# A change to a kernel

A Trainium2 kernel in Tile. Each change is traced through the code before it is run; then its result is given, and at the end why.

## The inputs

From the reference program:

~~~python
kernel_name = 'mk_gnn_resnorm_d1_gnn_r8_7450f4'
_drawn_inputs = setup_inputs
def setup_inputs(seed: int=0):
    np.random.seed(seed)
    _w = jnp.asarray
    def _rec_inputs():
        import jax
        import jax.numpy as jnp
        _gk = jax.random.key(seed)
        x = -0.0002117 + 1 * jax.random.normal(jax.random.fold_in(_gk, 1), (12500, 256), jnp.float32)
        src = jax.random.randint(jax.random.fold_in(_gk, 2), (200000,), 0, 12500, jnp.int32)
        dst = jnp.minimum((12500 * jax.random.uniform(jax.random.fold_in(_gk, 3), (200000,)) ** 2.0).astype(jnp.int32), 99999)
        _o = jnp.argsort(dst, stable=True)
        src = src[_o]
        dst = dst[_o]
        return (x, src, dst)
    x, src, dst = _rec_inputs()
    def _L0_gnn_setup():
        import jax, jax.numpy as jnp
        import numpy as np
        N_NODES = 12500
        N_EDGES = 200000
        D_FEAT = 256
        HIDDEN = 256
        OUT = 256
        def _glorot(key, shape):
            fan_in, fan_out = shape
            lim = np.sqrt(6.0 / (fan_in + fan_out))
            return jax.random.uniform(key, shape, jnp.float32, -lim, lim)
        def _sage_conv(x, src, dst, W_l, b_l, W_r):
            msgs = x[src]
            agg = jax.ops.segment_sum(msgs, dst, num_segments=N_NODES)
            deg = jax.ops.segment_sum(jnp.ones((src.shape[0],), x.dtype), dst, num_segments=N_NODES)
            mean = agg / jnp.maximum(deg, 1.0)[:, None]
            return mean @ W_l + b_l + x @ W_r
        key = jax.random.key(seed)
        ks = jax.random.split(key, 8)
        x = jax.random.normal(ks[0], (N_NODES, D_FEAT), jnp.float32)
        edge_index = jax.random.randint(ks[1], (2, N_EDGES), 0, N_NODES, jnp.int64)
        return {'x': x, 'edge_index': edge_index, 'W1_l': _glorot(ks[2], (D_FEAT, HIDDEN)), 'b1': jnp.zeros((HIDDEN,), jnp.float32), 'W1_r': _glorot(ks[3], (D_FEAT, HIDDEN)), 'W2_l': _glorot(ks[4], (HIDDEN, HIDDEN)), 'b2': jnp.zeros((HIDDEN,), jnp.float32), 'W2_r': _glorot(ks[5], (HIDDEN, HIDDEN)), 'W3': _glorot(ks[6], (HIDDEN, OUT)), 'b3': jnp.zeros((OUT,), jnp.float32)}
    _L0_gnn_all = _L0_gnn_setup()
    _L0_gnn_in = {k: v for k, v in _L0_gnn_all.items() if k in ('W1_l', 'b1', 'W1_r', 'W2_l', 'b2', 'W2_r', 'W3', 'b3')}
    del _L0_gnn_all
    return {'x': x, 'src': src, 'dst': dst, 'L0_gnn_W1_l': _L0_gnn_in['W1_l'], 'L0_gnn_b1': _L0_gnn_in['b1'], 'L0_gnn_W1_r': _L0_gnn_in['W1_r'], 'L0_gnn_W2_l': _L0_gnn_in['W2_l'], 'L0_gnn_b2': _L0_gnn_in['b2'], 'L0_gnn_W2_r': _L0_gnn_in['W2_r'], 'L0_gnn_W3': _L0_gnn_in['W3'], 'L0_gnn_b3': _L0_gnn_in['b3']}
def setup_inputs(seed=0):
    import zlib
    import numpy as np
    out = dict(_drawn_inputs(seed))
    spreads = {'L0_gnn_b1': (0.0, 0.1), 'L0_gnn_b2': (0.0, 0.1), 'L0_gnn_b3': (0.0, 0.1)}
    factors = {}
    for name, (base, spread) in spreads.items():
        noise = np.random.default_rng([zlib.crc32(name.encode()), seed]).standard_normal(out[name].shape)
        drawn = base * np.exp(spread * noise) if base else spread * noise
        out[name] = jnp.asarray(drawn.astype(out[name].dtype))
    for name, factor in factors.items():
        out[name] = (out[name] * factor).astype(out[name].dtype)
    return out
~~~

## The kernel

This version passes the check below. Parts that the changes do not touch are left out, as marked.

~~~python
from contextlib import ExitStack
from itertools import chain, islice
import concourse.bass as bass
import concourse.tile as tile
from concourse import mybir
from concourse._compat import with_exitstack
F32 = mybir.dt.float32
F32R = mybir.dt.float32r
F16 = mybir.dt.float16
BF16 = mybir.dt.bfloat16
I32 = mybir.dt.int32
U16 = mybir.dt.uint16
U8 = mybir.dt.uint8
AF = mybir.ActivationFunctionType
OP = mybir.AluOpType
PSUM = bass.MemoryType.PSUM
DRAM = bass.MemoryType.DRAM
DVE = mybir.EngineType.DVE
# ... lines 19 to 21 left out
IN_ORDER = mybir.DependencyInfo(mybir.DependencyClass.NoSync, mybir.DependencyReason.DATA)
LANDED = mybir.DependencyInfo(mybir.DependencyClass.Sync, mybir.DependencyReason.DATA)
P = 128
LN_EPS = 1e-5
def kernel_body(tc, x, src, dst, w1l, b1, w1r, w2l, b2, w2r, w3, b3, out):
    args = (x, src, dst, w1l, b1, w1r, w2l, b2, w2r, w3, b3, out)
    with tc.tile_pool(name="flag", bufs=1) as pool:
# ... lines 29 to 52 left out
):
# ... lines 54 to 56 left out
    NB = -(-N // P)
    NC = D // P
    FIELDS, DIGIT = 4, 4
    NP = -(-NB // FIELDS)
    G, W = 4, 32
    NT = -(-E // P)
# ... lines 63 to 68 left out
    assert D % P == 0 and E % 2 == 0 and G * W == P and NB % 2 == 0
    def slack(t):
        return [by for since, by in SLACKS if since <= t][-1]
# ... lines 72 to 76 left out
    COUNTED = [(0, 512), (512, 1024), (1024, 1536), (1536, 2048), (2048, 2560)]
    HOT1, HOT2, N1 = 2560, 2560, 5
    NCG = len(COUNTED)
    def before_node(n, step):
        return max(t for t in range(0, NT, step) if t == 0 or at_most(t) < n)
    lows = [before_node(n0, G) for n0, _ in COUNTED]
    highs = [min(t for t in range(0, NT, G) if at_least(t) >= n1) for _, n1 in COUNTED]
    FROM1, FROM2 = before_node(HOT1, 2 * G), before_node(HOT2, 2 * G)
    NONE1, NONE2 = before_node(HOT1, G), before_node(HOT2, G)
    HT = highs[-1]
    HC = -(-HT // P)
    FIRST = P
    ROOMS = [5, 5, 7, 7] + [5] * 5 + [7] * 5 + [9] * 5 + [10] * 4
    WIDEST = max(ROOMS)
    assert HT <= 32 * len(ROOMS) and lows[1] >= FIRST
    def room(t):
        return ROOMS[t // 32]
    C0 = FROM1 // P
    MIXED2 = (FROM2, FROM2 + -(-(highs[-1] - FROM2) // (2 * G)) * 2 * G)
# ... lines 96 to 99 left out
    assert MIXED2[1] <= PAIRS
    LAST, SOON = 2, 4 * G
    LATE0 = (NB - LAST) * P
    assert FROM2 + SOON <= MIXED2[1] and groups[first2 + 1] == (FROM2 + 2 * G, 2)
# ... lines 104 to 108 left out
    h2_d = dram.tile([P, NB, 2, D], F32, name="h2_d")
    xw_d = dram.tile([P, NB, D], F32, name="xw_d")
    CW = DN + WIDEST
    count_d = dram.tile([P, NP, DN], U16, name="count_d")
    counted_only = ExitStack()
    ctx.enter_context(counted_only)
    count_tables = counted_only.enter_context(tc.tile_pool(name="count_tables", bufs=1, side="right"))
    src_t = consts.tile([P, (CH - C0) * P], I32, name="src_t")
    lo_t = consts.tile([P, (CH - C0) * P], BF16, name="lo_t")
    lo_t2 = consts.tile([P, MIXED2[1] - MIXED2[0]], BF16, name="lo_t2")
    lo2 = consts.tile([P, len(groups)], F32, name="lo2")
# ... lines 120 to 134 stand in the diff
    lanes_4 = count_tables.tile([P, P, G], BF16, name="lanes_4")
# ... lines 136 to 142 stand in the diff
    found = consts.tile([P, 2 * FIELDS], F32, name="found")
    hist = consts.tile([P, HC, WIDEST], BF16, name="hist")
    start = consts.tile([P, HC], F32, name="start")
    TESTS = 16
    bad = consts.tile([P, TESTS], F32, name="bad")
    nc.vector.memset(bad, 0.0)
    n_tests = 0
    def test(p=P, p0=0):
        nonlocal n_tests
        n_tests += 1
        assert n_tests <= TESTS
        return bad[p0:p0 + p, n_tests - 1:n_tests]
    early = ctx.enter_context(tc.tile_pool(name="early", bufs=1))
    chosen_pool = ctx.enter_context(tc.tile_pool(name="chosen", bufs=1))
# ... lines 157 to 165 left out
    offs, at = [], 0
    for g, n in enumerate(tiles_of):
        if g == N1:
            at = 0
        offs.append(spare[32:33, at:at + n].bitcast(I32) if g < N1 else lists[32:33, at:at + n])
        at += n
    assert sum(tiles_of[:N1]) <= RN + P
# ... lines 173 to 179 left out
    class Values:
        def __init__(self, row, i0, engine, top):
            self.row, self.i0, self.engine, self.top, self.have = row, i0, engine, top, {}
        def at(self, i):
            if i not in self.have:
                a = i - self.i0
                n = min(REGS, self.row.shape[1] - a)
                _, v = nc.values_load_multi_w_load_instructions(
                    self.row[0:1, a:a + n], engines=[self.engine], min_val=0, max_val=self.top,
                    skip_runtime_bounds_check_because="it is clamped where it is made")
                self.have = {i + k: v[k] for k in range(n)}
            return self.have[i]
    def select(g, r, second):
        t0, n = groups[g]
        lo, since = (lo_t2, MIXED2[0]) if second and t0 < MIXED2[1] else (lo_t, C0 * P)
        if second and t0 < FROM2 + SOON:
            lo, since = soon_lo, FROM2
        a = t0 - since + r
        one = chosen_pool.tile([P, G, W], F32, name="one", bufs=AHEAD + 2)
        nc.vector.tensor_tensor(
            one, lo[:, a:a + n * (G - 1) + 1:n].unsqueeze(2).to_broadcast([P, G, W]),
            lane_b[:, :W].unsqueeze(1).to_broadcast([P, G, W]), op=OP.is_equal)
# ... lines 202 to 209 left out
    AHEAD = 2
    class Gathers:
# ... lines 212 to 221 left out
        def step(self):
            before = self.last
# ... lines 224 to 226 left out
        def gathered(self, i):
            (gr, r), g = self.rounds[i], got[i % NGOT]
            t0, n = groups[gr]
            landing, at = [], {}
# ... lines 231 to 244 left out
            one, two = self.chosen.pop(i)
            if r == 0 and self.second:
                if self.halves is None:
# ... lines 248 to 252 left out
            if self.second and t0 < FROM2 + SOON and r == n - 1:
                for i in range(LAST):
                    for k in range(n):
                        for j in reversed(range(G)):
                            t = t0 + j * n + k
                            if t in self.some:
                                nc.tensor.matmul(part_ps[j * W:(j + 1) * W, :width], lhsT=missed[t][:, i],
                                                 rhs=last_h[i], start=False, stop=False)
            for j in reversed(range(G)):
                row = at.get(j, max(at))
                strip = nc.tensor.matmul(part_ps[j * W:(j + 1) * W, :width], lhsT=one[:, j],
                                         rhs=g[:, row, DW - width:], start=r == 0, stop=r == n - 1)
                for name in landing:
                    tc.add_manual_dep(strip.ins, name, LANDED, reason="rows of the other strips")
                landing = []
            strips.append(strip.ins.name)
# ... lines 269 to 271 left out
            nc.scalar.copy(some[:, :width], part_ps[:, :width])
            return gr, some, two
        def summed(self, gr, some, two, done):
# ... lines 275 to 279 left out
            n0 = self.at.at(gr)
            own = sums[:, :, bass.ds(n0, P)]
            if self.width > D:
                heads = [t.bitcast(BF16).rearrange("p (n h) -> p n h", h=2)[:, :, 1] for t in (some[:, :P], two)]
                nc.tensor.matmul(sum_ps[:, NC], lhsT=heads[0], rhs=heads[1], start=True, stop=True)
                deg = degs[:, bass.ds(n0, P)]
                adds.append(nc.vector.tensor_add(deg, deg, sum_ps[0:1, NC]).ins)
            assert min(at_most(groups[gr][0]), N) + P <= P * (
                RB + min(b for b in range(self.hot // P, NB + 1) if b not in done))
            adds.append(nc.vector.tensor_add(own, own, sum_ps[:, :NC]).ins)
    zero = consts.tile([P, 1], F32, name="zero")
    zeros = zero.unsqueeze(2).to_broadcast([P, NC, P])
    eps = consts.tile([P, 1], F32, name="eps")
    keep = ctx.enter_context(tc.tile_pool(name="keep", bufs=1))
    split = keep.tile([P, 2, 2, D], F32, name="split")
    assert NP * CW % 2 == 0 and len(COUNTED) == 5
    counts_flat = [keep.tile([P, 2 * NP * CW], U16, name=f"counts{i}") for i in range(2)]
    counts = [t[:, i * NP * CW:(i + 1) * NP * CW].rearrange("p (b d) -> p b d", b=NP)
              for t in counts_flat for i in range(2)]
    HELD = [counts[3], counts[2], counts[1], counts[0], counts[0]]
    EARLY_SPLITS = (5, 5, 5, 5)
# ... lines 301 to 307 stand in the diff
    dense_pool = ctx.enter_context(tc.tile_pool(name="dense_ps", bufs=1, space=PSUM))
    block_pool = None
    MOST, MOST_LATE = 4, 4
    HALF = {3: {1: 0, 2: 1}, 6: {1: 0, 2: 0, 3: 1, 4: 1, 5: 0}}
    GAP = {3: {1: 2, 2: 1}, 6: {1: 2, 2: 1, 3: 4, 4: 3, 5: 1}}
    SUMS = {3: 2, 6: 3}
    HELD_UP = {3: (2,), 6: (2, 3, 5)}
    BESIDE = 0.92
    ROUND, GROUP, DEGREE = (0.73, 0.24, 0.0), (0.46, 0.64, 0.37), (0.15, 0.23, 0.0)
    upto = {}
    given, out_of = set(), []
    load = [0.0, 0.0, 0.0]
    def layer(gathers, block, n_pieces, dense, room_for, left, late=iter(())):
# ... lines 321 to 334 left out
        def begin():
# ... lines 336 to 340 left out
            if waiting:
                b, *of = waiting.pop(0)
            elif tail and early < min(begun + 2, NB):
                b, of, early = early, [], early + 1
            else:
                return
            p = block(b, *of)
            next(p)
            queue.append([b, p, n_pieces - 1, turn + 1])
# ... lines 350 to 370 left out
        def summed(before):
# ... lines 372 to 376 left out
            while begun < left_after(before[0]):
                upto[begun] = len(adds)
                if begun >= early:
                    waiting.append((begun,))
# ... lines 381 to 400 left out
        for i in range(i0, n - left):
            before = gathers.step()
# ... lines 403 to 413 left out
        for i in range(n - left, n + 1):
            settled_before = set(upto)
            if i < n - 3:
                before = gathers.step()
# ... lines 418 to 441 left out
    def opened(words):
# ... lines 443 to 448 left out
        shift, word = words
# ... lines 450 to 455 left out
    def freed(load, n):
        if len(used) >= n and used[-n] < len(strips):
            tc.add_manual_dep(load.ins, strips[used[-n]], LANDED, reason="products done")
    PAIRS_IN, WIDE = 3, 4
    def loaded(b, back, table):
# ... lines 461 to 463 left out
        if table is h2_d:
            tc.add_manual_dep(load.ins, rows_after, LANDED, reason="the first layer's last gathers")
        return rows
    AHEAD_OF = set()
    def splitting():
# ... lines 469 to 503 left out
        ps, last = None, None
        for i in range(len(order)):
# ... lines 506 to 508 left out
            for v in range(2):
                x_t = transposed(raw[i][:, v, 1], turned(), "own_t")
                yield COST_TURN
                if last:
                    yield multiplied(*last)
                last = i, v, x_t
        yield multiplied(*last)
    def held(g):
        t = None
        def of(b):
# ... lines 519 to 523 left out
        return of
    def widened(b, counted, seen):
        wide = wide_pool.tile([P, DN], F32, name="wide", bufs=WIDE)
        if seen is None:
            nc.scalar.copy(wide.bitcast(F32R), counted)
# ... lines 529 to 532 left out
    def products(n0, counts_of, table, into, seen=None):
        ps = [pool.tile([P, DN], F32, name=name)
              for pool, name in ((dense_pool, "dense_ps"), (beside_pool, "beside_ps"))]
        rows, wide = {}, {}
        for b in range(0, NB, 2):
# ... lines 538 to 543 left out
            for u in (b, b + 1):
# ... lines 545 to 549 left out
                used.append(len(strips))
                yield COST_PRODUCT
        assert all(b in given for b in out_of)
        out_of[:] = range(n0 // P, (n0 + DN) // P)
        for i, t in enumerate(into):
            for c in range(NC):
                nc.scalar.copy(t[:, c], ps[c][:, i * 256:(i + 1) * 256])
            for j in range(256 // P):
                yield n0 // P + i * (256 // P) + j, t[:, :, j * P:(j + 1) * P]
    def count(g, to):
        lo_g = lows[g]
        off_near = Values(offs[g], lo_g, DVE, NEAR - room(FIRST - 1))
        off_act = Values(offs[g], lo_g, ACT, COUNTED[g][1] - COUNTED[g][0])
        n_pick = 0
        ahead, made, copies = {}, {}, []
        if lo_g < FIRST:
# ... lines 566 to 619 stand in the diff
                    yield 0.0, 0.0, 0.6
    def degrees(blocks):
        ps = beside_pool.tile([P, DN], F32, name="beside_ps")
        for b in range(blocks):
            n0 = b * P
            chunks = [c for c in range(HC) if at_most((c + 1) * P) + WIDEST > n0 and at_least(c * P) <= n0 + P]
            for c in chunks:
                begins = work.tile([P, P + WIDEST], BF16, name="begins")
                nc.vector.tensor_scalar(begins, steps[:, :P + WIDEST], start[:, c:c + 1], float(WIDEST - n0),
                                        op0=OP.subtract, op1=OP.is_equal)
                for k in range(WIDEST):
                    nc.tensor.matmul(ps[:, b:b + 1], lhsT=begins[:, WIDEST - k:WIDEST - k + P],
                                     rhs=hist[:, c, k:k + 1], start=c == chunks[0] and k == 0,
                                     stop=c == chunks[-1] and k == WIDEST - 1)
                yield COST_DEGREES
        deg = work.tile([P, blocks], F32, name="d_deg", bufs=1)
        nc.vector.tensor_scalar(deg, ps[:, :blocks], 1.0, None, op0=OP.max)
        nc.vector.reciprocal(rdeg[:, :blocks], deg)
# ... lines 638 to 649 stand in the diff
            p = min(left, key=lambda p: p[2] / p[1])
            cost = next(p[0], None)
            if cost is None:
                left.remove(p)
            else:
                p[2] += max(cost)
                yield cost
    def moved(out, in_):
        for b0 in range(0, NP, PART):
            nc.sync.dma_start(out[:, b0:b0 + PART], in_[:, b0:b0 + PART])
            yield COST_REST
    def dense(waiting, made):
        ready = []
        for p in made:
            if isinstance(p[0], float):
                yield p
            else:
                ready.append(p)
        waiting.extend(ready)
    def counting(*gs):
# ... lines 670 to 672 left out
        return one_by_one(), sum(max(count_cost(t)) for g in gs for t in range(lows[g], highs[g]))
    def moving(out, in_):
        return moved(out, in_), NP // PART * max(COST_REST)
    def passed(waiting, g, table, into, seen=None):
        return dense(waiting, products(COUNTED[g][0], held(g), table, into, seen)), NB * max(COST_PRODUCT)
    def late_rows():
        nonlocal soon_src
        assert SOON <= HOT1 // P
        soon_src = work.tile([P, SOON], I32, name="soon_src", tag="d_deg", bufs=1)
        soon_key = work.tile([P, SOON], F32, name="soon_key", tag="begins")
        soon_far = work.tile([P, SOON], F32, name="soon_far", tag="begins")
        e = FROM2 - C0 * P
        nc.vector.tensor_copy(soon_key, src_t[:, e:e + SOON])
        nc.vector.tensor_scalar(soon_src, soon_key, float(LATE0 - 1), None, op0=OP.min)
        nc.vector.tensor_scalar(soon_key, soon_key, -float(LATE0), None, op0=OP.add)
        nc.vector.tensor_scalar(soon_far, soon_key, 0.0, 1000.0, op0=OP.is_ge, op1=OP.mult)
        nc.vector.tensor_tensor(soon_lo, soon_far, lo_t2[:, :SOON], op=OP.add)
        yield COST_REST
        ps = [count_pool.tile([P, 512], F32, name="count_ps") for _ in range(LAST)]
        live = range(NONE2, FROM2 + SOON)
        for t in live[::2]:
            c = t - FROM2
            from_last = work.tile([P, 2, LAST * P], BF16, name="from_last", tag="low")
# ... lines 696 to 702 stand in the diff
                for i in range(LAST):
                    at = (t + k - live.start) * W
                    nc.tensor.matmul(ps[i][:, at:at + W], lhsT=from_last[:, k, i * P:(i + 1) * P], rhs=to[:, k],
                                     start=True, stop=True)
            yield 0.3, 0.9, 0.0
        for i in range(LAST):
            part = work.tile([P, len(live), W], BF16, name="missed", tag="x_sb")
            nc.scalar.copy(part, ps[i][:, :len(live) * W].rearrange("p (t w) -> p t w", w=W))
            missed[i] = part
        yield 0.0, 0.0, 0.9
    def stages_1(waiting):
# ... lines 714 to 718 left out
        rows_pool = layer_1.enter_context(tc.tile_pool(name="rows_1", bufs=1))
        wide_pool = rows_pool
        into = [rows_pool.tile([P, NC, 256], F32, name=f"sums_{i}", bufs=1) for i in range(2)]
        counted = chain(*(count(g, HELD[g]) for g in (2, 1, 0)))
        cost = sum(counting(g)[1] for g in (2, 1, 0)) / 3
        steps_of = sum(highs[g] - lows[g] for g in (2, 1, 0)) // 3
        assert highs[2] - lows[2] < steps_of and highs[1] - lows[1] < steps_of
        yield [passed(waiting, 3, x2_d, into), (chain(late_rows(), islice(counted, steps_of)), cost + 7.0),
               moving(count_d, HELD[3][:, :, :DN])]
        yield [passed(waiting, 2, x2_d, into), (islice(counted, steps_of), cost)]
        yield [passed(waiting, 1, x2_d, into), (counted, cost)]
        yield [passed(waiting, 0, x2_d, into), counting(4)]
        yield [passed(waiting, 4, x2_d, into)]
    def stages_2(waiting):
        into = sums_a, sums_b
        HELD[3] = HELD[0]
        for g in (0, 4, 2, 1, 3):
            yield [passed(waiting, g, h2_d, into, seen[:, :, g])] + (
                [moving(HELD[3][:, :, :DN], count_d)] if g == 4 else [])
    def all_found():
        sums_of = work.tile([P, FIELDS], F32, name="sums_of", bufs=1)
        nc.vector.tensor_reduce(found[:, FIELDS:], seen.rearrange("p k g b -> p k (g b)"),
                                axis=mybir.AxisListType.X, op=OP.add)
        ps = block_bank()
# ... lines 743 to 745 left out
        n_bad = work.tile([1, 1], F32, name="n_bad", bufs=1)
        nc.vector.tensor_reduce(n_bad, sums_of[0:1], axis=mybir.AxisListType.X, op=OP.add)
        nc.vector.tensor_scalar(flag, n_bad, n_unfit, 1.0, op0=OP.add, op1=OP.min)
# ... lines 749 to 754 left out
    def load_rows(table, n_rows, b, name, tag=None, pool=None):
        t = (pool or work).tile([P, D], F32, name=name, tag=tag or name)
# ... lines 757 to 761 left out
    def transposed(t, ps, name, tag=None, relu=False):
# ... lines 763 to 778 left out
    def settled(op, since):
        for add in adds[since:]:
            tc.declare_no_dep(op.ins, add, reason="these sums are of later blocks")
        tc.add_manual_dep(op.ins, adds[since - 1].name, LANDED, reason="the block's sums")
    def sage(b, agg, since, wl, own):
        ps = block_bank()
# ... lines 785 to 803 left out
    def first_block(b, agg=None):
        assert b in AHEAD_OF
# ... lines 806 to 808 left out
        deg_row, since = None, None
        yield 0.0, 0.0, 0.0
        def summed(ps):
# ... lines 812 to 814 left out
            since = upto[b]
# ... lines 816 to 843 left out
    def last_block(b, agg=None):
        h_sb = load_rows(h_d, NB * P, b, "h_sb", pool=h_pool)
        of_ring = agg is None
        since = None
# ... lines 848 to 850 left out
        ps = block_bank()
# ... lines 852 to 856 left out
        if of_ring:
            overlap(b, False)
            agg, _ = ring(b)
            since = upto[b]
# ... lines 861 to 886 left out
        def tile(self, shape, dtype, name):
            n = 1
            for s in shape[1:]:
                n *= s
            size = n * (2 if dtype in (BF16, F16, U16) else 4)
            a, self.at = self.at, -(-(self.at + size) // 32) * 32
            assert self.at <= 2 * NP * CW * 2, (name, self.at)
            t = self.flat[:shape[0], a // 2:(a + size) // 2]
            t = t if dtype == U16 else t.bitcast(dtype)
            if len(shape) == 3:
                t = t.rearrange("p (a b) -> p a b", a=shape[1])
            return t
    soon_done, later_on = Area(counts_flat[0]), Area(counts_flat[1])
# ... lines 900 to 932 left out
    with nc.allow_non_contiguous_dma(reason="one edge of each tile"):
# ... lines 934 to 964 left out
    part = soon_done.tile([P, 1], I32, name="part")
    nc.gpsimd.iota(part, pattern=[[1, 1]], base=0, channel_multiplier=1)
# ... lines 967 to 976 left out
    def columns(t, cs, to, name, t0=0, a=None, b=None, bank=None, narrow=True):
        a, b = cs[0] * P if a is None else a, cs[1] * P if b is None else b
        for c0 in range(cs[0], cs[1], 4):
            n = min(4, cs[1] - c0)
            if bank is None:
                ps = su_ps.tile([P, 4, P], F32, name=name + "_ps", tag="col")
            else:
                ps = bank()
            for c in range(n):
                nc.tensor.transpose(ps[:, c], t[:, c0 - t0 + c], ident)
            i, j = max(a, c0 * P), min(b, (c0 + n) * P)
            own, flat = to[:, i - a:j - a], ps.rearrange("p c l -> p (c l)")[:, i - c0 * P:j - c0 * P]
            if narrow:
                nc.vector.tensor_scalar(own, flat, -2000.0, 32000.0, op0=OP.max, op1=OP.min)
            else:
                nc.scalar.copy(own, flat)
# ... lines 993 to 1012 left out
    def others(cs, hot, to, name, a=None, b=None, bank=None):
        c0, c1 = cs
# ... lines 1015 to 1031 left out
    nc.vector.tensor_scalar(q_ge, q_f, 0.0, None, op0=OP.is_ge)
    nc.vector.scalar_tensor_tensor(sel, q_f, float(W), q_ge, op0=OP.is_lt, op1=OP.mult)
    sel0 = soon_done.tile([1, P], F32, name="sel0")
    nc.vector.memset(sel0, -1.0)
    after = mixed_pool.tile([P, 4, P], F32, name="after", tag="mixed").rearrange("p a l -> p (a l)")[:, :len(groups)]
    nc.tensor.matmul(after, lhsT=sel, rhs=firsts, start=True, stop=False)
    nc.tensor.matmul(after, lhsT=sel0, rhs=firsts[0:1], start=False, stop=True)
    within = soon_done.tile([P, 1], I32, name="within")
    nc.vector.tensor_scalar(within, part, W - 1, None, op0=OP.bitwise_and)
    within_f = soon_done.tile([P, 1], F32, name="within_f")
    nc.vector.tensor_copy(within_f, within)
    first_tables = nc.vector.tensor_scalar(lo2, after, within_f, None, op0=OP.add)
    nc.vector.memset(ones, 1.0)
    nc.scalar.copy(sums.rearrange("p c n -> p (c n)"), zero.to_broadcast([P, NC * (RN + P)]))
    nc.scalar.copy(spare, zero.to_broadcast([P, RN + P]))
    in_order.close()
    def later(op):
        tc.add_manual_dep(op.ins, first_tables.ins.name, LANDED, reason="the first gathers' tables")
# ... lines 1050 to 1053 left out
    def some_split(n):
        nonlocal n_split
        for _ in range(n):
            n_split += next(splitter, None) is not None
    def early_round():
        before = gathers_1.step()
        if before:
            gathers_1.summed(*before, set())
    early_round()
    some_split(EARLY_SPLITS[0])
    later(nc.vector.tensor_copy(steps, steps_f))
    later(nc.vector.tensor_copy(lanes_4, lane.unsqueeze(2).to_broadcast([P, P, G])))
    bits = soon_done.tile([P, HC, P], I32, name="bits")
    low = soon_done.tile([P, HC, P], F32, name="low")
    later(nc.vector.tensor_scalar(bits, src_i[:, :HC], P - 1, None, op0=OP.bitwise_and))
    nc.vector.tensor_copy(low, bits)
    columns(low, (0, HC), low_t, "low", 0, 0, HT, narrow=False)
    early_round()
    some_split(EARLY_SPLITS[1])
    high = soon_done.tile([P, HC, P], F32, name="high")
    bits = soon_done.tile([P, HC, P], I32, name="bits2")
    nc.vector.tensor_scalar(bits, src_i[:, :HC], 8, 1, op0=OP.arith_shift_right, op1=OP.bitwise_and)
    nc.vector.tensor_scalar(high, bits, 15.0, 1.0, op0=OP.mult, op1=OP.add)
    nc.vector.tensor_scalar(bits, src_i[:, :HC], 7, 1, op0=OP.arith_shift_right, op1=OP.bitwise_and)
    nc.vector.tensor_scalar(low, bits, 255.0, 1.0, op0=OP.mult, op1=OP.add)
# ... lines 1079 to 1085 stand in the diff
    nc.vector.tensor_copy(high, bits)
    later(nc.vector.tensor_copy(start[:, 0:1], fours_i))
    nc.vector.tensor_copy(start[:, 1:], first[:, 1:HC])
    f1 = later_on.tile([1, HC * P], F32, name="f1")
    later(nc.vector.tensor_copy(f1, f1_i))
    off_f = later_on.tile([1, HC * P], F32, name="off_f")
    ends_of = later_on.tile([P, 2, HC], F32, name="ends_of")
    nc.vector.tensor_copy(ends_of[:, 0], start)
    later(nc.vector.tensor_copy(ends_of[:, 1], nxt_i[:, :HC, P - 1]))
    all_keys = later_on.tile([P, HC, P], F32, name="all_keys")
    nc.vector.scalar_tensor_tensor(all_keys, dst_f[:, :HC], float(NP), high, op0=OP.mult, op1=OP.add)
# ... lines 1097 to 1102 stand in the diff
        ats.reverse()
        at = ats[0]
# ... lines 1105 to 1115 stand in the diff
        nc.vector.tensor_scalar(offs[g], of, -float(COUNTED[g][0]), None, op0=OP.add)
        if lows[g] < FIRST:
            nc.vector.tensor_scalar(offs[g][:, :FIRST - lows[g]], of[:, :FIRST - lows[g]],
                                    float(int(at_most(FIRST))), None, op0=OP.min)
    tables_of(3)
    early_round()
    some_split(EARLY_SPLITS[3])
    setup_ps.close()
    def count_bank():
        return count_pool.tile([P, 512], F32, name="count_ps").rearrange("p (a l) -> p a l", l=P)
    def testing():
        for g in (2, 1, 0, *range(4, NCG)):
            tables_of(g, count_bank)
            yield 0.7, 3.0, 1.2
        others((MIXED2[0] // P, -(-MIXED2[1] // P)), HOT2, lo_t2, "lo2", *MIXED2, bank=count_bank)
        yield 0.5, 1.5, 0.0
        for k in range(FIELDS):
            within = scr[:, :HC]
            nc.vector.tensor_scalar(within, dst_f[:, :HC], float(HOT2), None, op0=OP.is_lt)
            nc.vector.scalar_tensor_tensor(within, unit_r, float((1, 256, 16, 4096)[k]), within, op0=OP.is_equal,
                                           op1=OP.mult, accum_out=found[:, k:k + 1])
        yield 0.0, 5.0, 0.0
        nxt_f = nxt_i.bitcast(F32)
        later(nc.vector.tensor_copy(nxt_f, nxt_i))
        nc.vector.scalar_tensor_tensor(scr, dst_f, 0.0, nxt_f, op0=OP.add, op1=OP.is_gt,
                                       accum_out=test())
        yield 0.0, 2.9, 0.0
        nc.vector.tensor_scalar(nxt_f, dst_f, float(N), None, op0=OP.is_lt)
        nc.vector.scalar_tensor_tensor(scr[:, C0:], rel[:, C0:], float(W), nxt_f[:, C0:], op0=OP.is_ge,
                                       op1=OP.mult, accum_out=test())
        yield 0.0, 2.4, 0.0
        scr2 = later_on.tile([P, len(groups)], F32, name="scr2")
        nc.vector.tensor_scalar(scr2, lo2, float(P), 0.0, op0=OP.is_ge, op1=OP.add,
                                accum_out=test())
        law, scr4 = (later_on.tile([1, NG], F32, name=name) for name in ("law", "scr4"))
        for sign in (-1, 1):
            for since, by in SLACKS:
                c = -(-since // G)
                later(nc.vector.tensor_scalar(law[:, c:], fours[:, c:], float(G) / NT,
                                              float(sign * by) / NT, op0=OP.mult, op1=OP.add))
            nc.vector.tensor_scalar(law, law, 0.0, None, op0=OP.max)
            nc.vector.tensor_tensor(law, law, law, op=OP.mult)
            nc.vector.tensor_scalar(scr4, f4[0:1], -float(sign), None, op0=OP.add)
            nc.vector.scalar_tensor_tensor(scr4, law, float(N), scr4, op0=OP.mult,
                                           op1=OP.is_gt if sign < 0 else OP.is_lt,
                                           accum_out=test(1))
            yield 0.0, 2.5, 0.0
        roomy = later_on.tile([P, HC], F32, name="roomy")
        nc.vector.memset(roomy, float(FAR))
        for t in range(0, HT, 32):
            n = min(32, HT - t)
            nc.vector.memset(roomy[t % P:t % P + n, t // P:t // P + 1], float(room(t)))
        yield 0.0, 2.2, 0.0
        nc.vector.tensor_tensor(rel[:, :HC], dst_f[:, :HC],
                                start.unsqueeze(2).to_broadcast([P, HC, P]), op=OP.subtract)
        nc.vector.scalar_tensor_tensor(scr[:, :HC], rel[:, :HC], 0.0,
                                       roomy.unsqueeze(2).to_broadcast([P, HC, P]),
                                       op0=OP.add, op1=OP.is_ge, accum_out=test())
# ... lines 1174 to 1197 left out
    with ExitStack() as layer_1:
        count_pool = layer_1.enter_context(tc.tile_pool(name="count_ps", bufs=3, space=PSUM))
# ... lines 1200 to 1205 left out
    rows_pool = ctx.enter_context(tc.tile_pool(name="rows_2", bufs=1))
# ... lines 1207 to 1229 left out
    for late in loads:
        tc.add_manual_dep(late.ins, gathers_2.landing[0], LANDED, reason="the first gathers")
# ... lines 1232 to 1248 left out
):
# ... lines 1250 to 1252 left out
    NB = -(-N // P)
    NC = D // P
    EP = max(p for p in range(1, P + 1) if E % p == 0)
    EC = E // EP
    NT = (E + NB * (P - 1)) // P
    NCHUNK = next(c for c in (4, 2, 1) if EC % c == 0)
    CW = EC // NCHUNK
# ... lines 1260 to 1290 left out
    with nc.allow_non_contiguous_dma(reason="a bias, one element per partition"):
# ... lines 1292 to 1294 left out
    def after(later, earlier, reason):
        tc.add_manual_dep(later.ins, earlier.ins.name, mybir.DependencyInfo(
            mybir.DependencyClass.Sync, mybir.DependencyReason.DATA), reason=reason)
    with tc.tile_pool(name="sort", bufs=1) as sort, \
            tc.tile_pool(name="scan", bufs=3) as scan, \
            tc.tile_pool(name="sort_ps", bufs=1, space=PSUM) as sort_ps:
# ... lines 1301 to 1319 left out
        before = sort.tile([P, P], F32, name="before")
        nc.vector.tensor_scalar(before, diff, 0.0, None, op0=OP.is_gt)
# ... lines 1322 to 1333 left out
        counts = sort_ps.tile([EP, NB], F32, name="counts")
        nc.tensor.matmul(counts, lhsT=ones[:EP, :EP], rhs=hist, start=True, stop=True)
# ... lines 1336 to 1344 left out
        last = sort.tile([EP, NB], F32, name="last")
# ... lines 1346 to 1368 left out
        for c in range(NCHUNK):
            c0 = c * CW
# ... lines 1371 to 1407 left out
    keep = ctx.enter_context(tc.tile_pool(name="keep", bufs=1))
# ... lines 1409 to 1417 left out
    work = ctx.enter_context(tc.tile_pool(name="work", bufs=2))
    hot = ctx.enter_context(tc.tile_pool(name="hot", bufs=4))
# ... lines 1420 to 1423 left out
    def aggregate(table, width):
        at = []
        for t in range(NT):
            if t % REGS == 0:
                n = min(REGS, NT - t)
                _, at = nc.values_load_multi_w_load_instructions(
# ... lines 1430 to 1435 left out
            one = hot.tile([P, P], F32, name="one")
            nc.vector.tensor_scalar(one, lane, lo_f[:, t:t + 1], None, op0=OP.is_equal)
            ps = agg_ps.tile([P, D + 1], F32, name="ps")
# ... lines 1439 to 1453 left out
        ps = tr_ps.tile([P, NC, 2, P], F32, name=name + "_ps", tag="tr")
# ... lines 1455 to 1493 left out
        ps = mm_ps.tile([P, NC, 2 * P], F32, name="h2_ps")
# ... lines 1495 to 1530 left out
def kernel(**inputs):
# ... lines 1532 to 1538 left out
    for name in _INS:
        a = _np.ascontiguousarray(inputs[name])
        arrays[f"in_{name}_dram"] = a
        args.append(nc.dram_tensor(f"in_{name}_dram", a.shape, _mybir.dt.from_np(a.dtype), kind="ExternalInput").ap())
    shape = inputs["x"].shape
    args.append(nc.dram_tensor("out_0_dram", shape, _mybir.dt.float32, kind="ExternalOutput").ap())
# ... lines 1545 to 1548 left out
~~~

## The check

Each version is built for the chip and then run in the instruction-level simulator with its race detector on. The run must end, and the outputs must be finite and agree with the reference within bounds. A version can fail by a data race, a semaphore race, a deadlock, NaN or inf, wrong values, a read of memory that it has not written, or a refusal by the build. The simulator fills memory that was never written with NaN and refuses most reads of bytes that still belong to an earlier tile. Tile gives a tile its slot at its first write; tiles of one tag take their slots in the order in which the code first writes them, while other ready work may be reordered; a deadlock over slots is found when the kernel is built.

## Change 1, to the kernel above

~~~diff
--- before.py
+++ after.py
@@ -120,15 +120,12 @@
     low_t = count_tables.tile([P, HT], BF16, name="low_t")
     spans = [(lows[g] // P, -(-highs[g] // P)) for g in range(NCG)]
     tiles_of = [highs[g] - lows[g] for g in range(NCG)]
-    after_from = [max(t, FIRST - G) for t in lows]
     def by_group(widths, dtype, name):
         t = count_tables.tile([P, sum(widths)], dtype, name=name)
         return t, [t[:, sum(widths[:i]):sum(widths[:i + 1])] for i in range(len(widths))]
     tables, key_t = by_group(tiles_of, F32, "tables")
     unit_t = count_tables.tile([P, HT], F32, name="unit_t")
-    unit_b = count_tables.tile([P, HT], BF16, name="unit_b")
-    _, after_t = by_group([highs[g] - after_from[g] for g in range(NCG)], BF16, "afters")
-    assert all(t % G == 0 for t in (*lows, *highs, *after_from))
+    assert all(t % G == 0 for t in (*lows, *highs))
     ident = consts.tile([P, P], F32, name="ident")
     LW = 130
     lanes_5 = consts.tile([P, 5, LW // 5 + 2], F16, name="lanes_5")
@@ -136,7 +133,7 @@
     PART = 5
     assert NP % PART == 0
     lane_b = consts.tile([P, P], BF16, name="lane_b")
-    SW = max(WIDEST * NP, P + WIDEST, LAST * P)
+    SW = max((WIDEST + 1) * NP, P + WIDEST, LAST * P)
     steps = count_tables.tile([P, SW], F16, name="steps")
     assert WIDEST * NP <= DN
     ones = consts.tile([P, 1], F32, name="ones")
@@ -301,7 +298,7 @@
     NEAR = int(at_most(FIRST)) + room(FIRST - 1)
     assert CW % 2 == 0 and 3 * NEAR <= CW
     near = counts_flat[1].bitcast(F32)[:, NP * CW // 2:].rearrange("p (b d) -> p b d", b=NP)[:, :, CW // 2 - NEAR:]
-    picks = [keep.tile([P, WIDEST * NP], BF16, name=f"pick{i}") for i in range(3)]
+    picks = [keep.tile([P, (WIDEST + 1) * NP], BF16, name=f"pick{i}") for i in range(4)]
     work = ctx.enter_context(tc.tile_pool(name="work", bufs=2))
     split_only = ExitStack()
     raw_pool = split_only.enter_context(tc.tile_pool(name="raw", bufs=1, side="right"))
@@ -566,54 +563,59 @@
             for b in range(0, NP, PART):
                 nc.scalar.copy(near[:, b:b + PART, :NEAR], zero.unsqueeze(2).to_broadcast([P, PART, NEAR]))
                 yield COST_REST
-        def zero_one(keys, n, name):
-            t = work.tile([P, n, G], BF16, name=name)
-            nc.vector.tensor_tensor(t, lanes_4[:, :n], keys.unsqueeze(1).to_broadcast([P, n, G]),
-                                    op=OP.is_equal)
-            return t
+        def columns_of(t):
+            return (room(t) + (t >= FIRST - 1)) * NP
         def pick(t):
             nonlocal n_pick
-            w, j, a = room(t), t % G, t - after_from[g]
+            n, j = columns_of(t), t % G
             i = n_pick % len(picks)
             r = picks[i]
             n_pick += 1
-            nc.vector.tensor_scalar(r[:, :w * NP], steps[:, :w * NP], key_t[g][:, t - lo_g:t - lo_g + 1],
+            nc.vector.tensor_scalar(r[:, :n], steps[:, :n], key_t[g][:, t - lo_g:t - lo_g + 1],
                                     unit_t[:, t:t + 1], op0=OP.is_equal, op1=OP.mult)
             if j == 0:
-                made["low"] = zero_one(low_t[:, t:t + G], P, "low")
-                if a >= 0:
-                    aft = zero_one(after_t[g][:, a:a + G], NP, "aft")
-                    nc.vector.tensor_tensor(aft, aft, unit_b[:, t:t + G].unsqueeze(1).to_broadcast([P, NP, G]),
-                                            op=OP.mult)
-                    made["aft"] = aft
-            return r, made["low"][:, :, j], made["aft"][:, :, j] if a >= 0 else None
-        before = None
+                low = made["low"] = work.tile([P, P, G], BF16, name="low")
+                nc.vector.tensor_tensor(low, lanes_4, low_t[:, t:t + G].unsqueeze(1).to_broadcast([P, P, G]),
+                                        op=OP.is_equal)
+            return r, made["low"][:, :, j]
+        before, held_in, taken = None, [], 0
         for t in range(lo_g, highs[g]):
             for u in (t, t + 1):
                 if u < highs[g] and u not in ahead:
                     ahead[u] = pick(u)
-            r, s, aft = ahead.pop(t)
-            w = room(t)
-            j, n_in = (t % G, G) if t < FIRST else (0, 1)
-            if j == 0:
-                ps = count_pool.tile([P, 512], F32, name="count_ps")
-            alone = t < FIRST or before is None
-            if not alone:
-                nc.tensor.matmul(ps[:, :NP], lhsT=before[0], rhs=before[1], start=True, stop=False,
-                                 skip_group_check=True)
-            nc.tensor.matmul(ps[:, :w * NP], lhsT=s, rhs=r[:, :w * NP], start=j == 0 and alone,
-                             stop=j == n_in - 1, skip_group_check=not alone)
-            of = ps[:, :w * NP].rearrange("p (d s) -> p s d", s=NP)
+            r, s = ahead.pop(t)
+            n = room(t) * NP
             if t < FIRST:
-                if j == n_in - 1:
-                    into = near[:, :, bass.ds(off_near.at(t - j), w)]
-                    nc.vector.tensor_tensor(into, into, of, op=OP.add)
+                j = t % G
+                if j == 0:
+                    ps = count_pool.tile([P, 512], F32, name="count_ps")
+                nc.tensor.matmul(ps[:, :n], lhsT=s, rhs=r[:, :n], start=j == 0, stop=j == G - 1)
+                if j == G - 1:
+                    into = near[:, :, bass.ds(off_near.at(t - j), room(t))]
+                    nc.vector.tensor_tensor(into, into, ps[:, :n].rearrange("p (d s) -> p s d", s=NP), op=OP.add)
             else:
-                copies.append(nc.scalar.copy(to[:, :, bass.ds(off_act.at(t), w)], of).ins)
-                if len(copies) > 1:
-                    tc.add_manual_dep(copies[-1], copies[-2].name, IN_ORDER, reason="later nodes' counts come last")
+                if not held_in:
+                    ps, taken = count_pool.tile([P, 512], F32, name="count_ps"), 0
+                    if before is not None:
+                        nc.tensor.matmul(ps[:, :NP], lhsT=before[0], rhs=before[1], start=True, stop=False,
+                                         skip_group_check=True)
+                held_in.append((t, taken))
+                last = t + 1 == highs[g] or len(held_in) == TOGETHER or taken + n + room(t + 1) * NP > 512
+                nc.tensor.matmul(ps[:, taken:taken + n + (0 if last else NP)], lhsT=s,
+                                 rhs=r[:, :n + (0 if last else NP)], start=taken == 0 and before is None,
+                                 stop=last, skip_group_check=True)
+                taken += n
+                if last:
+                    for u, a in held_in:
+                        of = ps[:, a:a + room(u) * NP].rearrange("p (d s) -> p s d", s=NP)
+                        copies.append(nc.scalar.copy(to[:, :, bass.ds(off_act.at(u), room(u))], of).ins)
+                        if len(copies) > 1:
+                            tc.add_manual_dep(copies[-1], copies[-2].name, IN_ORDER,
+                                              reason="later nodes' counts come last")
+                    held_in = []
             yield count_cost(t)
-            before = s, aft
+            if t >= FIRST - 1:
+                before = s, r[:, n:n + NP]
             if t == FIRST - 1:
                 for b in range(0, NP, PART):
                     nc.scalar.copy(to[:, b:b + PART, :NEAR], near[:, b:b + PART, :NEAR])
@@ -638,12 +640,13 @@
     COST_DEGREES, COST_REST, COST_SPLIT = (0.5, 0.25, 0.0), (0.0, 0.0, 0.3), (0.95, 1.25, 0.7)
     COST_TURN, COST_AHEAD = (0.5, 0.0, 0.37), (0.95, 0.0, 0.0)
     COST_PRODUCT = (1.0, 0.2, 0.62)
+    TOGETHER = 2
     def count_cost(t):
         n = room(t) * NP
         on_dve = 0.34 + 0.00026 * n
         if t < FIRST:
             return n / 2350, on_dve + (0.5 if t % G == G - 1 else 0.0), 0.0
-        return n / 2350 + 0.06, on_dve + 0.1, 0.24 + 0.00094 * n
+        return (n + NP / 2) / 2350 + 0.03, on_dve, 0.24 + 0.00094 * n
     def mixed(*parts):
         left = [[what, whole, 0.0] for what, whole in parts]
         while left:
@@ -696,7 +699,7 @@
             for k in range(2):
                 nc.vector.tensor_scalar(from_last[:, k], steps[:, :LAST * P], soon_key[:, c + k:c + k + 1], None,
                                         op0=OP.is_equal)
-            to = work.tile([P, 2, W], BF16, name="to", tag="aft")
+            to = work.tile([P, 2, W], BF16, name="to")
             nc.vector.tensor_tensor(to, lo_t2[:, c:c + 2].unsqueeze(2).to_broadcast([P, 2, W]),
                                     lane_b[:, :W].unsqueeze(1).to_broadcast([P, 2, W]), op=OP.is_equal)
             for k in range(2):
@@ -1079,7 +1082,6 @@
     unit_r = later_on.tile([P, HC, P], F32, name="unit_r")
     nc.vector.tensor_tensor(unit_r, low, high, op=OP.mult)
     columns(unit_r, (0, HC), unit_t, "unit", 0, 0, HT, narrow=False)
-    nc.vector.tensor_copy(unit_b, unit_t)
     early_round()
     some_split(EARLY_SPLITS[2])
     nc.vector.tensor_scalar(bits, src_i[:, :HC], 9, None, op0=OP.arith_shift_right)
@@ -1097,6 +1099,15 @@
     most_c = max(b - a for a, b in spans)
     ats = [later_on.tile([P, 2, HC], F32, name=f"at{i}") for i in range(2)]
     keys = [later_on.tile([P, most_c, P], F32, name=f"key{i}") for i in range(2)]
+    rooms = later_on.tile([P, HC], F32, name="rooms")
+    for t in range(0, HT, 32):
+        n = min(32, HT - t)
+        nc.vector.memset(rooms[t % P:t % P + n, t // P:t // P + 1], float(room(t) * NP) if t >= FIRST else 0.0)
+    is_last = later_on.tile([P, 1], F32, name="is_last")
+    nc.vector.tensor_copy(is_last, part)
+    nc.vector.tensor_scalar(rooms[:, 0:1], is_last, float(FIRST - 1), float(room(FIRST - 1) * NP),
+                            op0=OP.is_ge, op1=OP.mult)
+    shifted = later_on.tile([P, 1, HC], F32, name="shifted").rearrange("p one c -> p (one c)")
     def tables_of(g, bank=None):
         c0, c1 = spans[g]
         n = c1 - c0
@@ -1105,11 +1116,20 @@
         nc.vector.tensor_scalar(at[:, :, :n], ends_of[:, :, c0:c1], float(COUNTED[g][0]),
                                 float(COUNTED[g][1]), op0=OP.max, op1=OP.min)
         nc.vector.tensor_scalar(at[:, :, :n], at[:, :, :n], float(NP), None, op0=OP.mult)
-        for i, (to, name, since) in enumerate(((key_t[g], "key", lows[g]), (after_t[g], "aft", after_from[g]))):
-            key = keys[i]
-            nc.vector.tensor_tensor(key[:, :n], all_keys[:, c0:c1],
+        key, aft = keys
+        for i in range(2):
+            nc.vector.tensor_tensor(keys[i][:, :n], all_keys[:, c0:c1],
                                     at[:, i, :n].unsqueeze(2).to_broadcast([P, n, P]), op=OP.subtract)
-            columns(key, (c0, c1), to, name, c0, since, highs[g], bank=bank, narrow=False)
+        shift = shifted[:, :n]
+        nc.vector.tensor_tensor(shift, at[:, 0, :n], at[:, 1, :n], op=OP.subtract)
+        nc.vector.tensor_tensor(shift, shift, rooms[:, c0:c1], op=OP.add)
+        if c0 == 0:
+            nc.vector.scalar_tensor_tensor(shift[:, 0:1], rooms[:, 0:1], 0.0, shift[:, 0:1], op0=OP.is_gt,
+                                           op1=OP.mult)
+        nc.vector.scalar_tensor_tensor(aft[:, :n], aft[:, :n], 0.0, shift.unsqueeze(2).to_broadcast([P, n, P]),
+                                       op0=OP.is_ge, op1=OP.mult)
+        nc.vector.tensor_tensor(key[:, :n], key[:, :n], aft[:, :n], op=OP.add)
+        columns(key, (c0, c1), key_t[g], "key", c0, lows[g], highs[g], bank=bank, narrow=False)
         of = off_f[:, lows[g]:highs[g]]
         nc.vector.tensor_scalar(of, f1[:, lows[g]:highs[g]], float(COUNTED[g][0]), float(COUNTED[g][1]),
                                 op0=OP.max, op1=OP.min)
~~~

### Trace

1. Hunks in order.
 - Tables: `after_from`, `unit_b` and `after_t` go; the assert shrinks.
 - `SW` becomes `max((WIDEST + 1) * NP, ...)`, widening `steps`.
 - `picks`: four tiles of `(WIDEST + 1) * NP` BF16 instead of three of `WIDEST * NP`.
 - `count`: the after-product now comes from extra columns of `r`; up to `TOGETHER` tiles share one `count_ps` bank; tag "aft" goes.
 - Costs: `TOGETHER = 2` and new numbers.
 - `late_rows`: `to` gets its own tag.
 - Setup: the `unit_b` copy goes; `rooms`, `is_last` and `shifted` are new tiles of `later_on`.
 - `tables_of`: `aft` is folded into `key`, with one `columns` call per group.

2. Sizes. N = 12500, so NB = 98 and NP = 25. WIDEST = 10, giving (10+1)*25 = 275 and SW = 275. Values up to 274 are exact in F16. The line that makes `steps_f` is left out. Each pick is 550 bytes, four of them against three of 500. `unit_b` and the afters leave the right side. "to" is 2*32*2 = 128 bytes per buffer, where "aft" held 25*4*2 = 200. Growth is small and the full total cannot be formed.

3. Is the shared PSUM bank legal? Take room 10: n = 250. First tile: taken = 0, and the test 0+250+250 > 512 is false, so `last` is false and the matmul covers [0, 275). The second has taken = 250 and `len(held_in) == TOGETHER`, so it covers [250, 500). With room 5, the first covers [0, 150) and the second [125, 250). At the last tile of a group `t + 1 == highs[g]` short-circuits before `room(t + 1)`. Nothing passes 512 fp32, one bank.

4. Accumulation bits. When `before` exists, its matmul has `start=True` over [0, 25), which clears the bank's bits; the next has `start=False`, adding on [0, 25) and overwriting up to n+25. The second tile adds on [n, n+25), where the first put its after-counts, and overwrites the rest. Without `before`, `start=taken == 0 and before is None` clears. The flags agree with the Trainium skill's PSUM page, which says a matmul without the first flag adds only where a bit is set.

5. Is a pick overwritten while live? At t, `ahead` holds t and t+1 and `before` holds t-1's `r`: three of four tiles. Tile records the re-use in any case. `before` is set from t = 127, where `columns_of(127)` = (7+1)*25 = 200 and `r[:, 175:200]` was written. At 126 only 175 columns exist and `before` stays None. The range holds.

6. Key arithmetic. `key` = K - at0 and `aft` = K - at1, both already multiplied by NP. `shift` = at0 - at1 + room*NP. Where aft >= 0, key + shift = K - at1 + room*NP, exactly the extra columns. In column 0 only partition 127 gets 175; the others are zeroed by `is_gt` times `mult`. `is_last` copies `part`, an iota made earlier in `soon_done`, and Area never hands its bytes out again. The formula is right where `rooms` is written.

7. Who writes `rooms`? The writes are `nc.vector.memset(rooms[t % P:t % P + n, t // P:t // P + 1], ...)` for t in steps of 32 below HT, with n = min(32, HT - t). Column 0 is rewritten whole. There is no full memset before the loop, whereas `roomy` in `testing` begins with `nc.vector.memset(roomy, float(FAR))`. Does the loop cover all 128 partitions of the last column?

8. HT by hand. ROOMS has 4+5+5+5+4 = 23 entries, and `assert HT <= 32 * len(ROOMS)` gives HT <= 736. NT = 1563. The law tested in `testing` is N*(t/NT)^2 shifted by slack; it gives 2096 at t = 640 and reaches 2560 near t = 707. So HT = `highs[-1]` lies above 704 and at most at 736. HC = 6, and column 5 stands for t = 640..767.

9. Loop trips.
 - t = 0: partitions 0..31, column 0.
 - t = 352: partitions 96..127, column 2.
 - t = 640: partitions 0..31, column 5.
 - t = 672: 32..63.
 - t = 704: partitions from 64, with n = HT - 704 <= 32, so at most 64..95.
 No trip writes partitions 96..127 of column 5.

10. Is it read? `spans[4][1]` = -(-HT // 128) = 6. `testing` runs `tables_of(g, count_bank)` for g = 4, where `nc.vector.tensor_tensor(shift, shift, rooms[:, c0:c1], op=OP.add)` reads column 5 on all 128 partitions. `tables_of(3)` meets it sooner if highs[3] exceeds 640, and 2048 nodes are reached near t = 633 before slack; group 4 meets it whatever the slack.

11. Could those bytes have been written before? `later_on` is an Area over `counts_flat[1]` and `self.at` only advances, so `rooms` gets bytes that no other Area tile had. Printed writers through `counts` and `near` run in `count`. Lines 900 to 932 are left out and no printed line fills the area. The bytes are therefore never written and hold NaN.

12. Consequence beyond the read. The multiply by `is_ge` does not mask it: 0 times NaN is NaN, so `aft` and then `key` are NaN on partitions 96..127. `columns` sends the chunk through the PE with `ident`. `shifted` and `is_last` themselves are written before being read.

13. The rest, briefly. The `unit_b` and `after_t` uses are all gone in the printed code. The new VectorE operands are SBUF fp32, aligned, on whole partitions. The memset starts at 0, 32, 64 and 96 are those `roomy` uses. Copies out of the shared bank keep the IN_ORDER chain, so later tiles' columns overwrite earlier tails.

14. Weighing. Bank sharing and key folding close. The tail of the last column of `rooms` does not: it is read on every schedule, during setup or testing, before any output. NaN further on is only its result, so a read of never-written memory is the fault expected first.

Verdict before the run: it reads memory that it has not written, or goes out of bounds (chance of passing: 6 in 100).

### Result

The version read memory that it had not written, or went out of bounds.

~~~text
RuntimeError: Attempt to read data for sbuf tensor counts1_118 (id: 37) accessed memory that's partially uninitialized
~~~

## Trying a fix

Steps 7 to 11 found this fault. The message's `counts1_118` is `counts_flat[1]`, the tensor under `later_on`, where `rooms` lies; the partly uninitialized part fits partitions 96..127 of column 5. A full memset of `rooms` before the loop, as `roomy` has, supplies them.

~~~diff
--- before.py
+++ after.py
@@ -1101,4 +1101,5 @@
     keys = [later_on.tile([P, most_c, P], F32, name=f"key{i}") for i in range(2)]
     rooms = later_on.tile([P, HC], F32, name="rooms")
+    nc.vector.memset(rooms, 0.0)
     for t in range(0, HT, 32):
         n = min(32, HT - t)
~~~

The memset writes all 128 partitions of all HC columns, and the later writes replace the parts in use, in order on one engine and tracked by Tile. The tail then gives finite keys in columns past `highs[4]`, which `columns` cuts off. No bytes are added. `shifted`, `is_last` and both halves of `keys` are written before their reads. What is left is the change itself: the shared banks, which only this run can show. Chance of passing: 77 in 100.

The patched version passed the check.

The pass confirms that the unwritten part of `rooms` was the whole fault the check met. The patch cures it: every partition holds a defined value before `tables_of` reads, and no overlap or part of the change is given up. The range 96..127 is the least left unwritten; with `HT` below 736 it starts lower. The shared banks and picks passed in the simulator only, and the patched version was not run on a chip.

## Why change 1 failed

The deciding rule, from the check, is that memory must be written before a VectorE instruction reads it, on every partition an operand spans, even where the result is later cut off. In the passing kernel `rooms` did not exist; the after-products had a key table of their own, built from tables written over whole columns. Its counterpart `roomy` begins with a full memset.

On a chip the leftover bytes stand for tiles past HT, whose transposed columns `columns` drops. Finite leftovers would probably do nothing; NaN or Inf bits could spread through the product with `ident`. Not run.

The trace in hindsight. The verdict before the run was right. Steps 7 to 10 decided it, and they hold. Recounted: NT 1563, 2096 nodes at t = 640, 2048 near t = 633, picks of 550 bytes, bank use up to 500 of 512. One sentence of step 11 is false: the printed writers through `counts` do not all run in `count`, since `stages_2` also has `moving(HELD[3][:, :, :DN], count_d)`, which writes `counts[3]` in `counts_flat[1]`. It belongs to the second layer, after the tables are made, so the conclusion stands. Step 13 is also false where it says that the new VectorE operands are SBUF fp32: `nc.vector.tensor_copy(is_last, part)` reads `part`, which is I32, the picks and `low` in `count` are BF16, `steps` is F16, and the rewritten `tensor_tensor` into `near` reads `ps` in PSUM. No part of the fault hangs on that. Step 8 leaned on the left-out `at_least` and slack values, through the printed law. Step 11 rested on lines 900 to 932 not filling the bytes of `rooms`; the message and the pass after one memset of `rooms` bear that out. Step 12's NaN in `aft` and `key` was not run. The patched version keeps the shared bank and folded keys and passes, which supports steps 3 to 6 in the simulator only.

To carry over. When a new table is filled piece by piece up to some count, work out which partitions and columns the pieces leave out, and look for any write that covers them, such as a full memset, before a read that takes them in.
